# A change to a kernel

A Trainium2 kernel in raw Bass. Each change is traced through the code before it is run; then its result is given, and at the end why.

## The inputs

The reference program's inputs, by name, type and shape:

~~~text
x: float32 [128, 64, 1024]
itok_B_8_3872: int32 [128]
L0_cond_log_dt: float32 [64]
L0_cond_C: float32 [64, 64, 2]
L0_cond_log_A_real: float32 [64, 64]
L0_cond_A_imag: float32 [64, 64]
L0_cond_D: float32 [64]
L0_ffn_route_w: float32 [8, 1024]
L0_ffn_A: float32 [8, 16, 1024]
L0_ffn_Bw: float32 [8, 1024, 16]
~~~

## The kernel

This version passes the check below. Parts that the changes do not touch are left out, as marked.

~~~python
import concourse.bass as bass
import numpy as np
from concourse import mybir
from contextlib import ExitStack
F32 = mybir.dt.float32
F32R = mybir.dt.float32r
I32 = mybir.dt.int32
ALU = mybir.AluOpType
ACT = mybir.ActivationFunctionType
AX = mybir.AxisListType
P = 128
ROUND = 12582912.0
TURN = 6.283185
def conv_ffn_kernel(nc, x, lens, log_dt, Cw, log_A_real, A_imag, D, route_w, Aw, Bw, out):
    B, H, L = x.shape
    N = A_imag.shape[1]
    E, R, _ = Aw.shape
    ER = E * R
    NB = L // P
    NE = NB // 2
    Q = 2 * P
    NS = NE - 1
    NW = ER + E
    HALF = L // 2
# ... lines 25 to 27 left out
    with ctx:
        def sb(name, shape, dt=F32):
            return ctx.enter_context(nc.sbuf_tensor(name, shape, dt))
        def bank(name):
            return ctx.enter_context(nc.psum_tensor(name, [P, 512], F32))
        def sem(name):
            return ctx.enter_context(nc.semaphore(name))
        ident = sb("ident", [P, P])
        twin = sb("twin", [P, P])
        egrid = sb("egrid", [P, Q])
# ... lines 38 to 55 left out
        V, VH, VL, RHO = range(4)
# ... lines 57 to 61 left out
        RHO_PARTS = [(0, H // 8), (H // 8, 3 * H // 8), (H // 2, H // 2)]
# ... lines 63 to 80 left out
        cprod = sb("cprod", [H, 2, 2, N])
        Craw = sb("Craw", [H, 2, N])
        CA = sb("CA", [H, 2, N])
        warm = sb("warm", [P, 1])
        phase = sb("phase", [H, 2, N])
        rr = sb("rr", [H, 2 * N])
        er = sb("er", [H, 2 * N])
        sine = sb("sine", [H, 2, N])
        sine_half = sb("sine_half", [H, 2, N])
        cm1 = sb("cm1", [H, 2, N])
        xt = [sb(f"xt{s}", [P, L]) for s in range(4)]
        Xhi = [sb(f"Xhi{s}", [P, 2, HALF], F32R) for s in range(2)]
        Xlo = [sb(f"Xlo{s}", [P, 2, HALF], F32R) for s in range(2)]
        xeven = sb("xeven", [P, HALF])
        turns_h = [sb(f"turns_h{s}", [P, Q]) for s in range(2)]
        turns_t = [sb(f"turns_t{s}", [P, Q]) for s in range(2)]
        whole = [sb(f"whole{s}", [P, Q]) for s in range(2)]
        frac1 = [sb(f"frac1_{s}", [P, Q]) for s in range(2)]
        frac2 = sb("frac2", [P, Q])
        fraction = [sb(f"fraction{s}", [P, Q]) for s in range(2)]
        wave = [sb(f"wave_{s}", [P, Q]) for s in range(2)]
        wave1 = sb("wave1", [P, Q])
        Grev = [sb(f"Grev{s}", [P, Q]) for s in range(2)]
        Ghi = [sb(f"Ghi{s}", [P, Q], F32R) for s in range(4)]
        Glo = [sb(f"Glo{s}", [P, Q], F32R) for s in range(4)]
        Mx = [sb(f"Mx{s}", [P, P + 1]) for s in range(2)]
        kcol = [sb(f"kcol{s}", [P, 2]) for s in range(2)]
        Bhi = [sb(f"Bhi{s}", [P, 2, P], F32R) for s in range(2)]
        Blo = [sb(f"Blo{s}", [P, 2, P], F32R) for s in range(2)]
        Traw = [sb(f"Traw{s}", [P, Q]) for s in range(2)]
        Thi = [sb(f"Thi{s}", [P, 2, P], F32R) for s in range(2)]
        Tlo = [sb(f"Tlo{s}", [P, 2, P], F32R) for s in range(2)]
        Sf = [sb(f"Sf{s}", [P, NS * P]) for s in range(2)]
        brought = sb("brought", [P, P])
        Shi = [sb(f"Shi{s}", [P, NS * P], F32R) for s in range(2)]
        Slo = [sb(f"Slo{s}", [P, NS * P], F32R) for s in range(2)]
        Y = sb("Y", [P, 2, NE, P])
        top = sb("top", [P, 1])
        rank = sb("rank", [P, E])
        best = sb("best", [P, 1])
        gate = sb("gate", [P, E])
        wh = sb("wh", [P, ER])
        whi = [sb(f"whi{s}", [P, P], F32R) for s in range(2)]
        wlo = [sb(f"wlo{s}", [P, P], F32R) for s in range(2)]
        ost = [sb(f"ost{s}", [P, L]) for s in range(2)]
        kdram = nc.dram_tensor("kdram", [2, P + Q], F32, kind="Internal").ap()
        psX = [bank("psXe"), bank("psXo")]
        psY = [bank("psYe"), bank("psYo")]
        psS = bank("psS")
        psZ = bank("psZ")
        psO = [bank("psO0"), bank("psO1")]
        psB = psO[0][:, :].rearrange("p (j w) -> p j w", j=2)[:, :, 0:P + 1]
        psWh = psZ[:, 256:256 + P]
        in_logs = sem("in_logs")
        in_par = sem("in_par")
        in_len = sem("in_len")
        in_D = sem("in_D")
        in_rw = sem("in_rw")
        in_A = sem("in_A")
        in_B = sem("in_B")
        pad_done = sem("pad_done")
        consts = sem("consts")
        cols_set = sem("cols_set")
        zero_row = sem("zero_row")
        v_set = sem("v_set")
        phases_done = sem("phases_done")
        sines_done = sem("sines_done")
        pack1_done = sem("pack1_done")
        pack2_done = sem("pack2_done")
        exps_set = sem("exps_set")
        den_set = sem("den_set")
        rden_set = sem("rden_set")
        ca_set = sem("ca_set")
        g_set = sem("g_set")
        tabs_turned = sem("tabs_turned")
        tab_done = sem("tab_done")
        rho_done = sem("rho_done")
        mag_done = sem("mag_done")
        mask_done = sem("mask_done")
        w_turned = sem("w_turned")
        w_done = sem("w_done")
        b_turned = sem("b_turned")
        bhi_set = sem("bhi_set")
        blo_set = sem("blo_set")
        x_in = [sem(f"x_in{s}") for s in range(4)]
        k_out = [sem(f"k_out{s}") for s in range(2)]
        t_in = [sem(f"t_in{s}") for s in range(2)]
        o_out = [sem(f"o_out{s}") for s in range(2)]
        turns_done = sem("turns_done")
        whole_done = sem("whole_done")
        frac1_done = sem("frac1_done")
        frac2_done = sem("frac2_done")
        frac_done = sem("frac_done")
        wave_done = sem("wave_done")
        wave1_done = sem("wave1_done")
        grev_done = sem("grev_done")
        ghi_done = sem("ghi_done")
        glo_done = sem("glo_done")
        mx_done = sem("mx_done")
        b_mm = sem("b_mm")
        kcol_done = sem("kcol_done")
        bhi_done = sem("bhi_done")
        blo_done = sem("blo_done")
        thi_done = sem("thi_done")
        tlo_done = sem("tlo_done")
        xt_done = sem("xt_done")
        xhi_done = sem("xhi_done")
        xeven_done = sem("xeven_done")
        xlo_even = sem("xlo_even")
        xlo_odd = sem("xlo_odd")
        s_mm = sem("s_mm")
        s0_copied = sem("s0_copied")
        brought_done = sem("brought_done")
        s_carried = sem("s_carried")
        shi_done = sem("shi_done")
        slo_done = sem("slo_done")
        y_mm = sem("y_mm")
        y_masked = sem("y_masked")
        z_mm = sem("z_mm")
        top_done = sem("top_done")
        rank_done = sem("rank_done")
        best_done = sem("best_done")
        gate_done = sem("gate_done")
        wh_done = sem("wh_done")
        wh_turned = sem("wh_turned")
        whi_done = sem("whi_done")
        wlo_done = sem("wlo_done")
        up_mm = sem("up_mm")
        added = sem("added")
        block = ctx.enter_context(nc.Block())
        class Head:
            def __init__(self, n):
                self.n = n
                self.half = n // 2
                self.quarter = n // 4
                self.s2 = n % 2
                self.s4 = n % 4
                self.there = 0 <= n < H
        def is_head(h, *numbers):
            return h.n in numbers
        def exponents(eng, start, n):
            heads = slice(start, start + n)
            eng.tensor_tensor(rho16[:, heads, :],
                              tab1[:, RHO, heads].rearrange("p (h a) -> p h a", a=1).to_broadcast([P, n, G16]),
                              grid16[:, :].rearrange("p (a g) -> p a g", a=1).to_broadcast([P, n, G16]),
                              ALU.mult).then_inc(rho_done, 1)
        def need(eng, s, count):
            if count > 0:
                eng.wait_ge(s, count)
        def run_steps(step):
            for i in range(H + 1):
                step(lambda d, i=i: Head(i + d))
        def col(t, h):
            return t[:, h.n:h.n + 1]
        def eo(t, j):
            return t[:, j, :]
        @block.sync
        def _(sp):
            sp.dma_start(logs[:, 0:N], log_A_real).then_inc(in_logs, 16)
            sp.dma_start(A_im[:, :], A_imag).then_inc(in_par, 16)
            sp.dma_start(C_nat[:, :, :], Cw).then_inc(in_par, 16)
            def head_rows(t, h):
                return bass.AP(t.tensor, h.n * L, [[H * L, P], [1, L]])
            def load_x(h):
                need(sp, added, (h.n - 3) * 2)
                sp.dma_start(xt[h.s4][:, :], head_rows(x, h)).then_inc(x_in[h.s4], 16)
            def turn_kernel(h):
                need(sp, thi_done, h.n - 1)
                need(sp, tlo_done, h.n - 1)
                need(sp, kcol_done, h.n * 2 + 2)
                with nc.allow_non_contiguous_dma(reason="a column of numbers"):
                    sp.dma_start(bass.AP(kdram.tensor, h.s2 * (P + Q), [[1, P], [P, 2], [1, 1]]),
                                 kcol[h.s2][:, :].rearrange("p (j a) -> p j a", a=1)).then_inc(k_out[h.s2], 16)
                need(sp, k_out[h.s2], h.half * 16 + 16)
                sp.dma_start(Traw[h.s2][:, :],
                             bass.AP(kdram.tensor, h.s2 * (P + Q), [[1, P], [1, Q]])
                             ).then_inc(t_in[h.s2], 16)
            def store_half(h, j):
                need(sp, added, h.n * 2 + j + 1)
                half = slice(j * 512, (j + 1) * 512)
                sp.dma_start(bass.AP(out.tensor, h.n * L + j * 512, [[H * L, P], [1, 512]]),
                             ost[h.s2][:, half]).then_inc(o_out[h.s2], 16)
            def store(h):
                need(sp, added, h.n * 2 + 2)
                sp.dma_start(head_rows(out, h), ost[h.s2][:, :]).then_inc(o_out[h.s2], 16)
            def step(head):
                if head(2).there:
                    load_x(head(2))
                    turn_kernel(head(2))
                if head(-1).there and not is_head(head(-1), H - 1):
                    store(head(-1))
            load_x(Head(0))
            sp.dma_start(A_nat[:, :], Aw.rearrange("e r d -> (e r) d")).then_inc(in_A, 16)
            sp.dma_start(route_nat[:, :], route_w).then_inc(in_rw, 16)
            sp.wait_ge(zero_row, 2)
            sp.dma_start(Dcol[P - 1:P, :], D.rearrange("(a h) -> a h", a=1)).then_inc(in_D, 16)
            for s in range(2):
                sp.dma_start(kdram[s:s + 1, Q:Q + P], zeros[:, :]).then_inc(pad_done, 16)
            with nc.allow_non_contiguous_dma(reason="expert rows of 16"):
                for e in range(E):
                    sp.dma_start(B_nat[:, :, e * R:(e + 1) * R],
                                 Bw[e].rearrange("(j p) r -> p j r", p=P)).then_inc(in_B, 16)
            sp.dma_start(lens_i[:, :], lens.partition_broadcast(P)).then_inc(in_len, 16)
            load_x(Head(1))
            sp.wait_ge(pad_done, 32)
            for n in range(2):
                turn_kernel(Head(n))
            run_steps(step)
            for j in range(2):
                store_half(Head(H - 1), j)
            for s in range(2):
                sp.wait_ge(o_out[s], 16 * (H // 2 + s))
                sp.wait_ge(k_out[s], 16 * (H // 2))
                sp.wait_ge(t_in[s], 16 * (H // 2))
        @block.gpsimd
        def _(pool):
            pool.memset(zeros[:, :], 0.0).then_inc(zero_row, 1)
            pool.memset(Dcol[:, :], 0.0).then_inc(zero_row, 1)
            pool.memset(ident[:, :], 0.0).then_inc(consts, 1)
            pool.memset(twin[:, :], 0.0).then_inc(consts, 1)
            pool.iota(egrid[:, :], pattern=[[-1, Q]], base=Q - 1, channel_multiplier=0,
                      allow_small_or_imprecise_dtypes=True).then_inc(consts, 1)
            pool.iota(grid16[:, :], pattern=[[-1, G16]], base=G16 - 1, channel_multiplier=0,
                      allow_small_or_imprecise_dtypes=True).then_inc(consts, 1)
            pool.iota(desc[:, :], pattern=[[-1, E]], base=E, channel_multiplier=0,
                      allow_small_or_imprecise_dtypes=True).then_inc(consts, 1)
            pool.iota(posn[:, :], pattern=[[P, NB]], base=0, channel_multiplier=1,
                      allow_small_or_imprecise_dtypes=True).then_inc(consts, 1)
            pool.wait_ge(consts, 6)
            pool.affine_select(out=ident[:, :], in_=ident[:, :], compare_op=ALU.not_equal, fill=1.0,
                               base=0, pattern=[[-1, P]], channel_multiplier=1).then_inc(consts, 1)
            pool.affine_select(out=twin[:, :], in_=twin[:, :], compare_op=ALU.not_equal, fill=1.0,
                               base=N, pattern=[[-1, P]], channel_multiplier=1).then_inc(consts, 1)
            pool.wait_ge(consts, 8)
# ... lines 315 to 321 left out
            def over(t):
                return t.rearrange("h (a n) -> h a n", a=1).to_broadcast([H, 2, N])
            pool.wait_ge(in_par, 32)
            pool.tensor_tensor(sq[:, 1, :], Ai, Ai, ALU.mult).then_inc(g_set, 1)
# ... lines 326 to 340 left out
            def turn_parts(h):
                need(pool, whole_done, h.n + 1)
                need(pool, frac2_done, h.n - 1)
                pool.tensor_tensor(frac1[h.s2][:, :], whole[h.s2][:, :], turns_h[h.s2][:, :],
                                   ALU.subtract).then_inc(frac1_done, 1)
# ... lines 346 to 362 left out
            def g_lo(h):
                need(pool, ghi_done, h.n + 1)
                need(pool, y_mm, (h.n - 3) * 2)
                pool.tensor_tensor(Glo[h.s4][:, :], Grev[h.s2][:, ::-1], Ghi[h.s4][:, :].bitcast(F32),
                                   ALU.subtract).then_inc(glo_done, 1)
            def t_lo(h):
                need(pool, thi_done, h.n + 1)
                need(pool, y_mm, (h.n - 1) * 2)
                pool.tensor_tensor(Tlo[h.s2][:, :, :].rearrange("p a b -> p (a b)"), Traw[h.s2][:, ::-1],
                                   Thi[h.s2][:, :, :].rearrange("p a b -> p (a b)").bitcast(F32),
                                   ALU.subtract).then_inc(tlo_done, 1)
            def x_lo(h):
                need(pool, xeven_done, h.n + 1)
                need(pool, y_mm, (h.n - 1) * 2)
                pool.tensor_tensor(Xlo[h.s2][:, 0, :], xeven[:, :], Xhi[h.s2][:, 0, :].bitcast(F32),
                                   ALU.subtract).then_inc(xlo_even, 1)
            def s_lo(h):
                need(pool, shi_done, h.n + 1)
                need(pool, y_mm, (h.n - 1) * 2)
                pool.tensor_tensor(Slo[h.s2][:, :], Sf[h.s2][:, :], Shi[h.s2][:, :].bitcast(F32),
                                   ALU.subtract).then_inc(slo_done, 1)
            def step(head):
                if head(0).there and not is_head(head(0), 0):
                    s_lo(head(0))
                if head(1).there:
                    x_lo(head(1))
                if head(3).there:
                    g_table(head(3))
                if head(1).there:
                    t_lo(head(1))
                if head(3).there:
                    g_lo(head(3))
                if head(4).there:
                    turn_parts(head(4))
            first = [Head(n) for n in range(4)]
            turn_parts(first[0])
            x_lo(first[0])
# ... lines 400 to 413 left out
        def _(act):
            with nc.allow_non_contiguous_dma(reason="64 numbers"):
                act.dma_start(logs[:, N:N + 1], log_dt.rearrange("(h a) -> h a", a=1)).then_inc(in_logs, 16)
            act.wait_ge(cols_set, 2)
            act.activation(warm[:, :], quarter[:, :], ACT.Sin)
            def turns(h):
                need(act, frac1_done, h.n - 1)
                need(act, whole_done, h.n - 1)
                act.activation(turns_h[h.s2][:, :], egrid[:, :], ACT.Identity,
                               scale=col(tab1[:, VH, :], h), bias=quarter[:, :]).then_inc(turns_done, 1)
                act.activation(turns_t[h.s2][:, :], egrid[:, :], ACT.Identity,
                               scale=col(tab1[:, V, :], h), bias=quarter[:, :]).then_inc(turns_done, 1)
            def sines(h):
                need(act, frac_done, h.n + 1)
                need(act, wave1_done, h.n - 1)
                act.activation(wave[h.s2][:, :], fraction[h.s2][:, :], ACT.Sin, scale=TURN).then_inc(wave_done, 1)
            def g_hi(h):
                need(act, grev_done, h.n + 1)
                need(act, y_mm, (h.n - 3) * 2)
                act.activation(Ghi[h.s4][:, :], Grev[h.s2][:, ::-1], ACT.Copy).then_inc(ghi_done, 1)
            def m_matrix(h):
                need(act, b_mm, h.n - 1)
                for j, table in enumerate((M0, M1)):
                    act.activation(Mx[h.s2][:, j * N:(j + 1) * N], twin[:, j * N:(j + 1) * N], ACT.Copy,
                                   scale=col(tab2[:, table, :], h)).then_inc(mx_done, 1)
                act.activation(Mx[h.s2][:, P:P + 1], col(tab2[:, CK, :], h), ACT.Copy).then_inc(mx_done, 1)
            def b_hi(h):
                need(act, b_mm, h.n + 1)
                need(act, k_out[h.s2], h.half * 16)
                act.activation(kcol[h.s2][:, 0:1], psB[:, 0, P:P + 1], ACT.Copy).then_inc(kcol_done, 1)
                act.activation(kcol[h.s2][:, 1:2], psB[:, 1, P:P + 1], ACT.Identity,
                               bias=Dcol[:, h.n:h.n + 1]).then_inc(kcol_done, 1)
                need(act, s_mm, h.n - 1)
                act.activation(Bhi[h.s2][:, :, :], psB[:, :, 0:P], ACT.Copy).then_inc(bhi_done, 1)
            def t_hi(h):
                need(act, t_in[h.s2], h.half * 16 + 16)
                need(act, y_mm, (h.n - 1) * 2)
                act.activation(Thi[h.s2][:, :, :].rearrange("p a b -> p (a b)"), Traw[h.s2][:, ::-1],
                               ACT.Copy).then_inc(thi_done, 1)
            def x_hi(h, j):
                need(act, xt_done, h.n * 2 + j + 1)
                need(act, y_mm, (h.n - 1) * 2)
                act.activation(eo(Xhi[h.s2], j), psX[j][:, :], ACT.Copy).then_inc(xhi_done, 1)
            def x_even(h):
                need(act, xlo_even, h.n)
                act.activation(xeven[:, :], psX[0][:, :], ACT.Copy).then_inc(xeven_done, 1)
            def first_state(h):
                need(act, s_mm, h.n + 1)
                need(act, shi_done, h.n - 1)
                need(act, slo_done, h.n - 1)
                act.activation(Sf[h.s2][:, 0:P], psS[:, 0:P], ACT.Copy).then_inc(s0_copied, 1)
            def s_hi(h):
                need(act, s_carried, h.n * 2 + 2)
                need(act, y_mm, (h.n - 1) * 2)
                act.activation(Shi[h.s2][:, :], Sf[h.s2][:, :], ACT.Copy).then_inc(shi_done, 1)
            def w_hi(h):
                need(act, wh_turned, h.n + 1)
                need(act, up_mm, (h.n - 1) * 2)
                act.activation(whi[h.s2][:, :], psWh, ACT.Copy).then_inc(whi_done, 1)
            def step(head):
                if head(0).there and not is_head(head(0), 0):
                    first_state(head(0))
                if head(4).there:
                    turns(head(4))
                if head(3).there:
                    m_matrix(head(3))
                if head(1).there and not is_head(head(0), 0):
                    x_hi(head(1), 0)
                    x_hi(head(1), 1)
                if head(0).there and not is_head(head(0), 0):
                    s_hi(head(0))
                if head(1).there and not is_head(head(0), 0):
                    x_even(head(1))
                if head(2).there:
                    b_hi(head(2))
                if head(3).there:
                    sines(head(3))
                if head(1).there:
                    t_hi(head(1))
                if head(-1).there:
                    w_hi(head(-1))
                if head(3).there:
                    g_hi(head(3))
            first = [Head(n) for n in range(4)]
            x_hi(first[0], 0)
            x_hi(first[0], 1)
            x_even(first[0])
            act.wait_ge(tabs_turned, 1)
            act.activation(tab1[:, :, :], psY[0][:, 0:4 * H].rearrange("p (t h) -> p t h", h=H),
                           ACT.Copy).then_inc(tab_done, 1)
            act.wait_ge(phases_done, 1)
            act.activation(sine[:, :, :], phase[:, :, :], ACT.Sin, scale=TURN).then_inc(sines_done, 1)
            act.activation(sine_half[:, :, :], phase[:, :, :], ACT.Sin, scale=TURN / 2).then_inc(sines_done, 1)
            act.wait_ge(consts, 10)
            act.wait_ge(tab_done, 1)
            turns(first[0])
            act.wait_ge(rho_done, 3)
            act.activation(magP[:, :, :], rho16[:, :, :], ACT.Exp, scale=float(G16)).then_inc(mag_done, 1)
            act.activation(magQ[:, :, :], rho16[:, :, :], ACT.Exp).then_inc(mag_done, 1)
            sines(first[0])
            act.wait_ge(tabs_turned, 2)
            act.activation(tab2[:, :, :], psY[1][:, 0:5 * H].rearrange("p (t h) -> p t h", h=H),
                           ACT.Copy).then_inc(tab_done, 1)
            act.wait_ge(tab_done, 2)
            m_matrix(first[0])
            turns(first[1])
            m_matrix(first[1])
            act.wait_ge(in_D, 16)
            b_hi(first[0])
            sines(first[1])
            turns(first[2])
            g_hi(first[0])
            b_hi(first[1])
            g_hi(first[1])
            for j in range(2):
                act.wait_ge(b_turned, j + 1)
                act.activation(Bw_hi[:, j * 512:(j + 1) * 512], psY[j][:, :],
                               ACT.Copy).then_inc(bhi_set, 1)
            t_hi(first[0])
            first_state(first[0])
            sines(first[2])
            m_matrix(first[2])
            x_hi(first[1], 0)
            x_hi(first[1], 1)
            x_even(first[1])
            turns(first[3])
            s_hi(first[0])
            g_hi(first[2])
            run_steps(step)
        @block.vector
        def _(dve):
            count = [0]
            def link(ins, but=0):
                count[0] += 1
                ins.then_inc(v_set, 1)
                dve.wait_ge(v_set, count[0] - but)
            TS, TT, STT = dve.tensor_scalar, dve.tensor_tensor, dve.scalar_tensor_tensor
            LOG2E, LN2_HI, LN2_LO = 1.4426950408889634, 0.693359375, -2.12194440e-4
            TAYLOR = (1 / 720, 1 / 120, 1 / 24, 1 / 6, 0.5, 1.0)
            def horner(p, r, c):
                return STT(p, p, c, r, ALU.add, ALU.mult)
            v, k, r, p, t = (ex[:, j, 0:N + 1] for j in range(5))
            dve.memset(quarter[0:N, :], -0.25).then_inc(cols_set, 1)
            dve.memset(quarter[N:P, :], 0.0).then_inc(cols_set, 1)
            dve.wait_ge(in_logs, 32)
            link(TS(v, logs[:, :], 88.0, -87.0, ALU.min, ALU.max))
            link(TS(k, v, LOG2E, ROUND, ALU.mult, ALU.add))
            link(TS(k, k, ROUND, None, ALU.subtract))
# ... lines 562 to 586 left out
            link(TS(V0, w[:, :], inv, None, ALU.mult), 1)
            link(TS(v, rr[:, :], 88.0, -87.0, ALU.min, ALU.max), 1)
            link(dve.tensor_copy(w12[:, :], w[:, :]), 1)
            link(TS(k, v, LOG2E, ROUND, ALU.mult, ALU.add), 1)
# ... lines 591 to 619 left out
            link(TS(t.bitcast(I32), t.bitcast(I32), 23, None, ALU.logical_shift_left), 1)
            TS(phase[:, :, :], phase[:, :, :], 0.5, -0.5, ALU.min, ALU.max).then_inc(phases_done, 1)
            dve.wait_ge(v_set, count[0])
            link(STT(er[:, :], p, 1.0, t, ALU.add, ALU.mult), 1)
# ... lines 624 to 631 left out
            def over(t):
                return t.rearrange("h (a n) -> h a n", a=1).to_broadcast([H, 2, N])
            def whole_turns(h):
                need(dve, turns_done, h.n * 2 + 2)
                need(dve, frac1_done, h.n - 1)
                dve.tensor_scalar(whole[h.s2][:, :], turns_t[h.s2][:, :], ROUND, ROUND,
                                  ALU.add, ALU.subtract).then_inc(whole_done, 1)
            def fractions(h):
                need(dve, frac1_done, h.n + 1)
                need(dve, frac_done, h.n)
                dve.scalar_tensor_tensor(frac2[:, :], egrid[:, :], col(tab1[:, VL, :], h), frac1[h.s2][:, :],
                                         ALU.mult, ALU.add).then_inc(frac2_done, 1)
            def clamp(h):
                need(dve, frac2_done, h.n + 1)
                need(dve, wave_done, h.n - 1)
                dve.tensor_scalar(fraction[h.s2][:, :], frac2[:, :], -0.5, 0.5,
                                  ALU.max, ALU.min).then_inc(frac_done, 1)
            def x_lo(h):
                need(dve, xhi_done, h.n * 2 + 2)
                need(dve, y_mm, (h.n - 1) * 2)
                dve.tensor_tensor(eo(Xlo[h.s2], 1), psX[1][:, :], eo(Xhi[h.s2], 1).bitcast(F32),
                                  ALU.subtract).then_inc(xlo_odd, 1)
            def largest(h):
                need(dve, z_mm, h.n + 1)
                need(dve, gate_done, h.n)
                dve.reduce_max(top[:, :], psZ[:, 0:E], axis=AX.X).then_inc(top_done, 1)
            def first_largest(h):
                need(dve, top_done, h.n + 1)
                dve.scalar_tensor_tensor(rank[:, :], psZ[:, 0:E], top[:, :], desc[:, :],
                                         ALU.is_equal, ALU.mult).then_inc(rank_done, 1)
            def first_best(h):
                need(dve, rank_done, h.n + 1)
                dve.reduce_max(best[:, :], rank[:, :], axis=AX.X).then_inc(best_done, 1)
            def gates(h):
                need(dve, best_done, h.n + 1)
                need(dve, wh_done, h.n)
                dve.tensor_scalar(gate[:, :], rank[:, :], best[:, :], top[:, :],
                                  ALU.is_equal, ALU.mult).then_inc(gate_done, 1)
            def gated(h):
                need(dve, gate_done, h.n + 1)
                need(dve, wh_turned, h.n)
                dve.tensor_tensor(wh[:, :].rearrange("p (e r) -> p e r", r=R),
                                  psZ[:, E:NW].rearrange("p (e r) -> p e r", r=R),
                                  gate[:, :].rearrange("p (e a) -> p e a", a=1)
                                  .to_broadcast([P, E, R]), ALU.mult).then_inc(wh_done, 1)
            def carry(h):
                need(dve, s0_copied, h.n + 1)
                for j in range(NS - 1):
                    need(dve, s_carried, h.n * 2 + j)
                    old, new = slice(j * P, (j + 1) * P), slice((j + 1) * P, (j + 2) * P)
                    for to, fr in ((slice(0, N), slice(N, P)), (slice(N, P), slice(0, N))):
                        dve.scalar_tensor_tensor(brought[to, :], Sf[h.s2][fr, old],
                                                 tab2[fr, BR, h.n:h.n + 1], psS[to, new],
                                                 ALU.mult, ALU.add).then_inc(brought_done, 1)
                    need(dve, brought_done, h.n * 4 + j * 2 + 2)
                    dve.scalar_tensor_tensor(Sf[h.s2][:, new], Sf[h.s2][:, old], col(tab2[:, LR, :], h),
                                             brought[:, :], ALU.mult, ALU.add).then_inc(s_carried, 1)
            def b_lo(h):
                need(dve, bhi_done, h.n + 1)
                need(dve, s_mm, h.n - 1)
                dve.tensor_tensor(Blo[h.s2][:, :, :], psB[:, :, 0:P], Bhi[h.s2][:, :, :].bitcast(F32),
                                  ALU.subtract).then_inc(blo_done, 1)
            def w_lo(h):
                need(dve, whi_done, h.n + 1)
                need(dve, up_mm, (h.n - 1) * 2)
                dve.tensor_tensor(wlo[h.s2][:, :], psWh, whi[h.s2][:, :].bitcast(F32),
                                  ALU.subtract).then_inc(wlo_done, 1)
            def cut(h, j):
                need(dve, y_mm, h.n * 2 + j + 1)
                need(dve, z_mm, h.n)
                dve.tensor_tensor(Y[:, j, :, :].rearrange("p a b -> p (a b)"), psY[j][:, :],
                                  mask[:, j, :, :].rearrange("p a b -> p (a b)"),
                                  ALU.mult).then_inc(y_masked, 1)
            def add(h, j):
                need(dve, up_mm, h.n * 2 + j + 1)
                need(dve, x_in[h.s4], h.quarter * 16 + 16)
                need(dve, o_out[h.s2], h.half * 16)
                half = slice(j * 512, (j + 1) * 512)
                dve.tensor_tensor(ost[h.s2][:, half], psO[j][:, :], xt[h.s4][:, half],
                                  ALU.add).then_inc(added, 1)
            def step(head):
                if head(0).there:
                    carry(head(0))
                if is_head(head(0), 0):
                    whole_turns(head(3))
                    x_lo(head(1))
                if head(-1).there:
                    largest(head(-1))
                if head(3).there:
                    fractions(head(3))
                if head(-1).there:
                    first_largest(head(-1))
                if head(3).there:
                    clamp(head(3))
                if head(-1).there:
                    first_best(head(-1))
                    gates(head(-1))
                    gated(head(-1))
                if head(1).there and not is_head(head(0), 0):
                    x_lo(head(1))
                if head(2).there:
                    b_lo(head(2))
                if head(-1).there:
                    w_lo(head(-1))
                if head(4).there:
                    whole_turns(head(4))
                if head(0).there:
                    cut(head(0), 0)
                    cut(head(0), 1)
                if head(-1).there:
                    add(head(-1), 0)
                    add(head(-1), 1)
            first = [Head(n) for n in range(4)]
            dve.wait_ge(v_set, count[0])
            dve.wait_ge(sines_done, 2)
# ... lines 747 to 773 left out
            dve.wait_ge(w_turned, 1)
            dve.tensor_copy(Wt[:, 0:4, E:NW], psZ[:, :].rearrange("p (c w) -> p c w", w=P)).then_inc(w_done, 1)
            dve.tensor_copy(Wt[:, 4:8, E:NW], psO[1][:, :].rearrange("p (c w) -> p c w", w=P)).then_inc(w_done, 1)
            dve.tensor_copy(Wt[:, :, 0:E], psS[:, 0:NB * E].rearrange("p (c w) -> p c w", w=E)).then_inc(w_done, 1)
# ... lines 778 to 781 left out
            for c in range(NB):
                TS(mask[:, c % 2, c // 2, :], lens_f[:, :], posn[:, c:c + 1], None,
                   ALU.is_gt).then_inc(mask_done, 1)
            b_lo(first[1])
            fractions(first[2])
            clamp(first[2])
            for j in range(2):
                dve.wait_ge(bhi_set, j + 1)
                TT(Bw_lo[:, j * 512:(j + 1) * 512], psY[j][:, :],
                   Bw_hi[:, j * 512:(j + 1) * 512].bitcast(F32), ALU.subtract).then_inc(blo_set, 1)
            dve.wait_ge(mask_done, NB)
            dve.wait_ge(tab_done, 2)
            run_steps(step)
        @block.tensor
        def _(pe):
            def three(dst, pairs, first, last):
                n = 3 * len(pairs)
                i = 0
                for (ah, al), (bh, bl) in pairs:
                    for a, b in ((ah, bh), (ah, bl), (al, bh)):
                        mm = pe.matmul(dst, a, b, start=first and i == 0, stop=last and i == n - 1,
                                       skip_group_check=True)
                        i += 1
                return mm
            def turn_x(h, j):
                need(pe, x_in[h.s4], h.quarter * 16 + 16)
                need(pe, *((xlo_odd, h.n) if j else (xeven_done, h.n)))
                for c in range(NE):
                    at = (2 * c + j) * P
                    last = pe.transpose(psX[j][:, c * P:(c + 1) * P], xt[h.s4][:, at:at + P], ident[:, :])
                last.then_inc(xt_done, 1)
            def project(h, j):
                need(pe, y_masked, h.n * 2 + j + 1)
                if j == 0:
                    need(pe, wlo_done, h.n)
                for c in range(NE):
                    last = pe.matmul(psZ[:, 0:NW], Y[:, j, c, :], Wt[:, 2 * c + j, :],
                                     start=(j == 0 and c == 0), stop=(j == 1 and c == NE - 1),
                                     skip_group_check=True)
                if j == 1:
                    last.then_inc(z_mm, 1)
            def bring(h):
                need(pe, xhi_done, h.n * 2 + 2)
                need(pe, xlo_even, h.n + 1)
                need(pe, xlo_odd, h.n + 1)
                need(pe, bhi_done, h.n + 1)
                need(pe, blo_done, h.n + 1)
                need(pe, s_carried, h.n * 2)
                w = NS * P
                three(psS[:, 0:w],
                      [((Bhi[h.s2][:, j, :], Blo[h.s2][:, j, :]), (Xhi[h.s2][:, j, 0:w], Xlo[h.s2][:, j, 0:w]))
                       for j in range(2)], True, True).then_inc(s_mm, 1)
            def inputs(h):
                need(pe, added, (h.n - 3) * 2 - 1)
                need(pe, blo_done, h.n)
                need(pe, mx_done, h.n * 3 + 3)
                need(pe, grev_done, h.n + 1)
                for j in range(2):
                    last = pe.matmul(psB[:, j, :], Grev[h.s2][:, j * P:(j + 1) * P],
                                     Mx[h.s2][:, :], start=True, stop=True, skip_group_check=True)
                last.then_inc(b_mm, 1)
            def within(h, j):
                need(pe, thi_done, h.n + 1)
                need(pe, tlo_done, h.n + 1)
                T = [(Thi[h.s2][:, j, :], Tlo[h.s2][:, j, :]) for j in range(2)]
                X = [(Xhi[h.s2][:, j, :], Xlo[h.s2][:, j, :]) for j in range(2)]
                if is_head(h, 0):
                    pe.wait_ge(blo_set, j + 1)
                need(pe, y_masked, h.n * 2 - 1 + j)
                three(psY[j][:, :], [(T[0], X[j])] + [(T[1], X[0])] * j, True, False)
            def from_states(h):
                need(pe, shi_done, h.n + 1)
                need(pe, slo_done, h.n + 1)
                need(pe, glo_done, h.n + 1)
                for j in range(2):
                    G = tuple(g[h.s4][:, j * P:(j + 1) * P] for g in (Ghi, Glo))
                    three(psY[j][:, P:512], [(G, (Shi[h.s2][:, :], Slo[h.s2][:, :]))],
                          False, True).then_inc(y_mm, 1)
            def turn_wh(h):
                need(pe, wh_done, h.n + 1)
                need(pe, wlo_done, h.n)
                pe.transpose(psWh, wh[:, :], ident[:, :]).then_inc(wh_turned, 1)
            def up(h, ahead):
                need(pe, whi_done, h.n + 1)
                need(pe, wlo_done, h.n + 1)
                if ahead.there:
                    need(pe, blo_done, ahead.n + 1)
                for j in range(2):
                    need(pe, added, h.n * 2 - 1 + j)
                    half = slice(j * 512, (j + 1) * 512)
                    three(psO[j][:, :], [((whi[h.s2][:, :], wlo[h.s2][:, :]),
                                          (Bw_hi[:, half], Bw_lo[:, half]))],
                          True, True).then_inc(up_mm, 1)
            def step(head):
                if head(0).there:
                    bring(head(0))
                if head(-1).there:
                    project(head(-1), 0)
                    project(head(-1), 1)
                if head(1).there:
                    turn_x(head(1), 0)
                    turn_x(head(1), 1)
                if head(2).there and not is_head(head(0), 0):
                    inputs(head(2))
                if head(0).there:
                    within(head(0), 0)
                    within(head(0), 1)
                if is_head(head(0), 0):
                    inputs(head(2))
                if head(-1).there:
                    turn_wh(head(-1))
                if head(0).there:
                    from_states(head(0))
                if head(-1).there:
                    up(head(-1), head(2))
            def turn_tables(pack, bank_, n):
                for t in range(n):
                    last = pe.transpose(bank_[:, t * H:(t + 1) * H],
                                        pack[:, t, :, :].rearrange("h a n -> h (a n)"), ident[0:H, 0:H])
                last.then_inc(tabs_turned, 1)
            first = [Head(n) for n in range(2)]
            pe.wait_ge(consts, 10)
            turn_x(first[0], 0)
            turn_x(first[0], 1)
            pe.wait_ge(pack1_done, 1)
            turn_tables(pack1, psY[0], 4)
            pe.wait_ge(in_A, 16)
            pe.wait_ge(in_rw, 16)
            for c in range(NB):
                cols = slice((c % 4) * P, (c % 4 + 1) * P)
                pe.transpose((psO[1] if c // 4 else psZ)[:, cols], A_nat[:, c * P:(c + 1) * P], ident[:, :])
            for c in range(NB):
                last = pe.transpose(psS[:, c * E:(c + 1) * E], route_nat[:, c * P:(c + 1) * P],
                                    ident[0:E, 0:E])
            last.then_inc(w_turned, 1)
            pe.wait_ge(pack2_done, 2)
            turn_tables(pack2, psY[1], 5)
            inputs(first[0])
            pe.wait_ge(in_B, 16 * E)
            for c in range(NB):
                cols = slice((c % 4) * P, (c % 4 + 1) * P)
                if c % 4 == 0:
                    pe.wait_ge(tab_done, c // 4 + 1)
                last = pe.transpose(psY[c // 4][:, cols], B_nat[:, c, :], ident[:, :])
                if c % 4 == 3:
                    last.then_inc(b_turned, 1)
            inputs(first[1])
            pe.wait_ge(w_done, 3)
            run_steps(step)
_INS = ['x', 'itok_B_8_3872', 'L0_cond_log_dt', 'L0_cond_C', 'L0_cond_log_A_real', 'L0_cond_A_imag',
        'L0_cond_D', 'L0_ffn_route_w', 'L0_ffn_A', 'L0_ffn_Bw']
def kernel(**inputs):
    import numpy as _np
    import concourse.bacc as _bacc
    from concourse import mybir as _mybir
    from concourse.bass_utils import run_bass_kernel_spmd as _run
    nc = _bacc.Bacc("TRN2", target_bir_lowering=False, num_devices=1)
    arrays, args = {}, []
    for name in _INS:
        a = _np.ascontiguousarray(inputs[name])
        arrays[f"in_{name}_dram"] = a
        args.append(nc.dram_tensor(f"in_{name}_dram", a.shape, _mybir.dt.from_np(a.dtype), kind="ExternalInput").ap())
    shape = inputs['x'].shape
    args.append(nc.dram_tensor("out_0_dram", shape, _mybir.dt.float32, kind="ExternalOutput").ap())
    conv_ffn_kernel(nc, *args)
    r = _run(nc, [arrays], core_ids=[0])
    return r.results[0]["out_0_dram"]
~~~

## The check

Each version is built for the chip and then run in the instruction-level simulator with its race detector on. The run must end, and the outputs must be finite and agree with the reference within bounds. A version can fail by a data race, a semaphore race, a deadlock, NaN or inf, wrong values, a read of memory that it has not written, or a refusal by the build. The simulator fills memory that was never written with NaN and refuses most reads of bytes that still belong to an earlier tile.

## Change 1, to the kernel above

~~~diff
--- before.py
+++ after.py
@@ -105,6 +105,7 @@
         Glo = [sb(f"Glo{s}", [P, Q], F32R) for s in range(4)]
         Mx = [sb(f"Mx{s}", [P, P + 1]) for s in range(2)]
         kcol = [sb(f"kcol{s}", [P, 2]) for s in range(2)]
+        krow = [sb(f"krow{s}", [2, P]) for s in range(2)]
         Bhi = [sb(f"Bhi{s}", [P, 2, P], F32R) for s in range(2)]
         Blo = [sb(f"Blo{s}", [P, 2, P], F32R) for s in range(2)]
         Traw = [sb(f"Traw{s}", [P, Q]) for s in range(2)]
@@ -131,6 +132,8 @@
         psO = [bank("psO0"), bank("psO1")]
         psB = psO[0][:, :].rearrange("p (j w) -> p j w", j=2)[:, :, 0:P + 1]
         psWh = psZ[:, 256:256 + P]
+        def psK(h):
+            return psX[h.n][0:2, 0:P] if h.n < 2 else psZ[0:2, 384:384 + P]
         in_logs = sem("in_logs")
         in_par = sem("in_par")
         in_len = sem("in_len")
@@ -179,6 +182,8 @@
         mx_done = sem("mx_done")
         b_mm = sem("b_mm")
         kcol_done = sem("kcol_done")
+        k_turned = sem("k_turned")
+        krow_done = sem("krow_done")
         bhi_done = sem("bhi_done")
         blo_done = sem("blo_done")
         thi_done = sem("thi_done")
@@ -244,13 +249,14 @@
             def load_x(h):
                 need(sp, added, (h.n - 3) * 2)
                 sp.dma_start(xt[h.s4][:, :], head_rows(x, h)).then_inc(x_in[h.s4], 16)
-            def turn_kernel(h):
+            def write_kernel(h):
+                need(sp, krow_done, h.n + 1)
+                need(sp, t_in[h.s2], h.half * 16)
+                sp.dma_start(bass.AP(kdram.tensor, h.s2 * (P + Q), [[P, 2], [1, P]]),
+                             krow[h.s2][:, :]).then_inc(k_out[h.s2], 16)
+            def skew_kernel(h):
                 need(sp, thi_done, h.n - 1)
                 need(sp, tlo_done, h.n - 1)
-                need(sp, kcol_done, h.n * 2 + 2)
-                with nc.allow_non_contiguous_dma(reason="a column of numbers"):
-                    sp.dma_start(bass.AP(kdram.tensor, h.s2 * (P + Q), [[1, P], [P, 2], [1, 1]]),
-                                 kcol[h.s2][:, :].rearrange("p (j a) -> p j a", a=1)).then_inc(k_out[h.s2], 16)
                 need(sp, k_out[h.s2], h.half * 16 + 16)
                 sp.dma_start(Traw[h.s2][:, :],
                              bass.AP(kdram.tensor, h.s2 * (P + Q), [[1, P], [1, Q]])
@@ -266,7 +272,8 @@
             def step(head):
                 if head(2).there:
                     load_x(head(2))
-                    turn_kernel(head(2))
+                    write_kernel(head(2))
+                    skew_kernel(head(2))
                 if head(-1).there and not is_head(head(-1), H - 1):
                     store(head(-1))
             load_x(Head(0))
@@ -284,7 +291,8 @@
             load_x(Head(1))
             sp.wait_ge(pad_done, 32)
             for n in range(2):
-                turn_kernel(Head(n))
+                write_kernel(Head(n))
+                skew_kernel(Head(n))
             run_steps(step)
             for j in range(2):
                 store_half(Head(H - 1), j)
@@ -439,12 +447,17 @@
                 act.activation(Mx[h.s2][:, P:P + 1], col(tab2[:, CK, :], h), ACT.Copy).then_inc(mx_done, 1)
             def b_hi(h):
                 need(act, b_mm, h.n + 1)
-                need(act, k_out[h.s2], h.half * 16)
+                need(act, k_turned, h.n - 1)
                 act.activation(kcol[h.s2][:, 0:1], psB[:, 0, P:P + 1], ACT.Copy).then_inc(kcol_done, 1)
                 act.activation(kcol[h.s2][:, 1:2], psB[:, 1, P:P + 1], ACT.Identity,
                                bias=Dcol[:, h.n:h.n + 1]).then_inc(kcol_done, 1)
                 need(act, s_mm, h.n - 1)
                 act.activation(Bhi[h.s2][:, :, :], psB[:, :, 0:P], ACT.Copy).then_inc(bhi_done, 1)
+            def k_row(h):
+                need(act, k_turned, h.n + 1)
+                need(act, wh_turned, h.n - 2)
+                need(act, k_out[h.s2], h.half * 16)
+                act.activation(krow[h.s2][:, :], psK(h), ACT.Copy).then_inc(krow_done, 1)
             def t_hi(h):
                 need(act, t_in[h.s2], h.half * 16 + 16)
                 need(act, y_mm, (h.n - 1) * 2)
@@ -488,6 +501,8 @@
                     b_hi(head(2))
                 if head(3).there:
                     sines(head(3))
+                if head(2).there:
+                    k_row(head(2))
                 if head(1).there:
                     t_hi(head(1))
                 if head(-1).there:
@@ -520,10 +535,12 @@
             m_matrix(first[1])
             act.wait_ge(in_D, 16)
             b_hi(first[0])
+            k_row(first[0])
             sines(first[1])
             turns(first[2])
             g_hi(first[0])
             b_hi(first[1])
+            k_row(first[1])
             g_hi(first[1])
             for j in range(2):
                 act.wait_ge(b_turned, j + 1)
@@ -806,6 +823,8 @@
             def turn_x(h, j):
                 need(pe, x_in[h.s4], h.quarter * 16 + 16)
                 need(pe, *((xlo_odd, h.n) if j else (xeven_done, h.n)))
+                if is_head(h, 1):
+                    pe.wait_ge(krow_done, j + 1)
                 for c in range(NE):
                     at = (2 * c + j) * P
                     last = pe.transpose(psX[j][:, c * P:(c + 1) * P], xt[h.s4][:, at:at + P], ident[:, :])
@@ -814,6 +833,7 @@
                 need(pe, y_masked, h.n * 2 + j + 1)
                 if j == 0:
                     need(pe, wlo_done, h.n)
+                    need(pe, krow_done, min(h.n + 3, H))
                 for c in range(NE):
                     last = pe.matmul(psZ[:, 0:NW], Y[:, j, c, :], Wt[:, 2 * c + j, :],
                                      start=(j == 0 and c == 0), stop=(j == 1 and c == NE - 1),
@@ -840,6 +860,14 @@
                     last = pe.matmul(psB[:, j, :], Grev[h.s2][:, j * P:(j + 1) * P],
                                      Mx[h.s2][:, :], start=True, stop=True, skip_group_check=True)
                 last.then_inc(b_mm, 1)
+            def turn_k(h):
+                need(pe, kcol_done, h.n * 2 + 2)
+                need(pe, krow_done, h.n)
+                if h.n < 2:
+                    need(pe, *((xlo_odd, 1) if h.n else (xeven_done, 1)))
+                need(pe, wh_done, h.n - 2)
+                need(pe, wlo_done, h.n - 3)
+                pe.transpose(psK(h), kcol[h.s2][:, :], ident[:, :]).then_inc(k_turned, 1)
             def within(h, j):
                 need(pe, thi_done, h.n + 1)
                 need(pe, tlo_done, h.n + 1)
@@ -888,6 +916,8 @@
                     within(head(0), 1)
                 if is_head(head(0), 0):
                     inputs(head(2))
+                if head(2).there:
+                    turn_k(head(2))
                 if head(-1).there:
                     turn_wh(head(-1))
                 if head(0).there:
@@ -917,6 +947,7 @@
             pe.wait_ge(pack2_done, 2)
             turn_tables(pack2, psY[1], 5)
             inputs(first[0])
+            turn_k(first[0])
             pe.wait_ge(in_B, 16 * E)
             for c in range(NB):
                 cols = slice((c % 4) * P, (c % 4 + 1) * P)
@@ -926,6 +957,7 @@
                 if c % 4 == 3:
                     last.then_inc(b_turned, 1)
             inputs(first[1])
+            turn_k(first[1])
             pe.wait_ge(w_done, 3)
             run_steps(step)
 _INS = ['x', 'itok_B_8_3872', 'L0_cond_log_dt', 'L0_cond_C', 'L0_cond_log_A_real', 'L0_cond_A_imag',
~~~

### Trace

1. The hunks, in order.
- SBUF `krow[s]`, shape [2, 128], fp32, two slots.
- `psK(h)`: `psX[h.n][0:2, 0:P]` for heads 0 and 1, else `psZ[0:2, 384:512]`.
- Semaphores `k_turned`, `krow_done`.
- SP: `turn_kernel` splits into `write_kernel` (krow to kdram; waits `krow_done`, `t_in`) and `skew_kernel` (waits `thi_done`, `tlo_done`, `k_out`); both call sites follow.
- ACT: `b_hi` waits `k_turned >= n-1` in place of `k_out`; new `k_row` copies psK to krow, in `step` and in the prologue after each `b_hi`.
- PE: `turn_x` of head 1 waits `krow_done >= j+1`; `project` waits `krow_done >= min(n+3, H)`; new `turn_k` transposes kcol into psK, in `step` before `turn_wh` and in the prologue after each `inputs`.

2. Values and legality. The old DMA put `kcol[p, j]` at `p + 128*j`. The transpose gives `psK[j, p] = kcol[p, j]`, and `[[P, 2], [1, P]]` writes row j at `128*j + p`. The addresses agree, and the pad at `Q:Q+P` is untouched. The transpose input is [128, 2] fp32 with the full `ident`, as the partition count requires; the output starts at partition 0 and spans 128 columns. In `psZ`, columns 384:512 miss `0:NW` (ER + E, with ER = 128 from `wh` transposed into `psWh`) and `256:384`.

3. Does the prologue deadlock? PE order: `turn_x(0)`, `turn_tables` of `pack1`, weight transposes, `turn_tables` of `pack2`, `inputs(0)`, `turn_k(0)`, B transposes, `inputs(1)`, `turn_k(1)`.
- `turn_k(0)` needs `kcol_done >= 2` from `b_hi(0)`, which needs `b_mm >= 1`, and `xeven_done >= 1` from the early `x_even(0)`. ACT reaches `b_hi(0)` needing only `tabs_turned >= 2`, given before `inputs(0)`.
- `k_row(0)` needs `k_turned >= 1`, met. ACT waits on `b_turned` only after `k_row(1)`, and PE gives it before `inputs(1)`.
- `turn_k(1)` needs `kcol_done >= 4`, `krow_done >= 1` and `xlo_odd >= 1`. DVE's `x_lo` for head 0 lies in lines left out; its place cannot be read. `b_lo(first[1])` needs `bhi_done >= 2`, which precedes `k_row(1)`, so it does not depend on `turn_k(1)`.
- SP `write_kernel(0)` and `(1)` wait `krow_done` 1 and 2; ACT's `t_hi(0)` comes after `k_row(1)`. No cycle in the printed lines.

4. Banks `psX` for heads 0 and 1. Readers of `psX[0]` for head 0 are `x_hi(0,0)` and `x_even(0)`. `turn_k(0)` waits `xeven_done >= 1`. `x_hi(0,0)` is covered by `kcol_done >= 2`, an increment later on ACT's FIFO queue. `psX[1]` is read by `x_hi(0,1)` and DVE `x_lo(0)`, which itself waits `xhi_done >= 2`; `xlo_odd >= 1` covers both. The next writer, `turn_x(1, j)`, waits `krow_done >= j+1`, so `k_row(j)` has finished reading.

5. Steady order, step i. PE: `project(i-1)`, `turn_x(i+1)`, `inputs(i+2)`, `within(i)`, `turn_k(i+2)`, `turn_wh(i-1)`, `from_states(i)`, `up(i-1)`. ACT: `b_hi(i+2)`, `sines`, `k_row(i+2)`, `t_hi(i+1)`, `w_hi(i-1)`.
- `k_row(i+2)` needs `k_turned >= i+3` and `wh_turned >= i`, that is `turn_wh(i-1)` in PE step i.
- Before these, PE runs `within(i)`, needing `thi_done >= i+1` from ACT step i-1 and `tlo_done >= i+1` from Pool step i-1. `within(i,1)` needs `y_masked >= 2i` from DVE step i-1.
- `turn_k(i+2)` needs `wh_done >= i`, from `gated(i-1)` in DVE step i. Ahead of it DVE needs `s0_copied` (ACT's first item), `z_mm >= i`, `frac1_done >= i+4` (Pool step i-1), `wave_done >= i+2` (ACT step i-2's `sines`). None waits on `k_row(i+2)`.
- `project(i-1)` needs `krow_done >= i+2`, which is `k_row(i+1)` in ACT step i-1.
- Step 0: ACT's prologue `x_hi(1, j)` needs `turn_x(1, j)`, which needs `krow_done` 1 and 2, both earlier on ACT. `inputs(2)` follows `within(0)`, then `turn_k(2)` needs `kcol_done >= 6` from `b_hi(2)`, reached after `s_hi(0)` and `g_hi(2)`. Those need `bring(0)`, DVE's `carry(0)` and Pool, none placed after `turn_k(2)` on PE. Pool's prologue and g_table are partly left out.
- Last trips: `k_row(H-1)` runs at i = H-3, so `krow_done` ends at H; `min(h.n + 3, H)` keeps `project(H-2)` and `project(H-1)` at H.

6. Bank `psZ`. The Trainium skill, "PSUM — Partial Sum Buffer", warns that two engines in one bank and quadrant collide even on disjoint columns, reads included. Partitions 0:2 share quadrant 0 with all other users. Step i = 5, so `turn_k(7)` and `k_row(7)`:
- DVE reads of head 4 (`largest`, `first_largest`, `gated`): `wh_done >= 5` orders them before `turn_k(7)`.
- `w_lo(3)`: `wlo_done >= 4` is `h.n - 3`, and it implies `w_hi(3)`.
- `k_row(6)`: `krow_done >= 7`.
- `turn_wh(4)` against `k_row(7)`: `wh_turned >= 5` holds the read until the write ends.
- `w_lo(4)` on DVE against `k_row(7)`: it waits `whi_done >= 5`, and `w_hi(4)` follows `k_row(7)` on ACT's FIFO queue.
- `project(5)` waits `krow_done >= 8`, and `largest(5)` waits `z_mm >= 6`.
- Written-bits: the project group for head 4 closes before `turn_k(7)`, and the next opens with `start=True`.

7. First use, `turn_k(2)` in step 0: `wh_done` and `wlo_done` counts are not positive. Earlier users are the A transposes and the DVE copy into `Wt`; `pe.wait_ge(w_done, 3)` precedes `run_steps`. `project(0)` in step 1 waits `krow_done >= 3`, covering `k_row(2)`. For `k_row(2)`, no `turn_wh` runs in step 0; `turn_wh(0)` follows `project(0)`.

8. SBUF and DRAM reuse.
- `kcol[s2]`: `b_hi(7)` waits `k_turned >= 6`, so `turn_k(5)` has read slot 1. `turn_k(7)` waits `kcol_done >= 16`.
- `krow[s2]`: `k_row(7)` waits `k_out[1] >= 48`, the DMAs of heads 1, 3, 5. The write for head 7 needs `krow_done >= 8`, so the count cannot pass 48 before the wait.
- kdram: `write_kernel(7)` waits `t_in[1] >= 48`, the skew read of head 5; `skew_kernel(7)` waits `k_out[1] >= 64`. The removed `kcol_done` wait is replaced by `krow_done`.
- `Traw`: the `thi_done` and `tlo_done` waits remain before its write.

9. Semaphores. `k_turned` and `krow_done` each have one incrementing engine. A DMA's increment is preceded on SP by a wait for the previous full count: `skew_kernel(5)` waited `k_out[1] >= 48` before `write_kernel(7)` issues, and `write_kernel(7)` waits `t_in[1] >= 48` before `skew_kernel(7)`. `t_hi(5)`'s wait for 48 precedes the next increment through `thi_done >= 6`. The final counts `16 * (H // 2)` are unchanged.

10. Forecast. No printed line yields a certain fault. The riskiest new access is `k_row`'s read of bank `psZ` beside `turn_wh`'s write, closed by `need(act, wh_turned, h.n - 2)`, with `need(pe, krow_done, min(h.n + 3, H))` on the other side. The remaining risks are the unseen place of DVE's `x_lo(0)` and orderings resting on ACT's queue. The version is expected to pass.

Verdict before the run: it passes the check (chance of passing: 80 in 100).

### Result

The version passed the check. It also gave the right result on a Trainium2 chip.

## Why change 1 passed

A near version failed with a data race:

~~~text
PsumBankConflict: PSUM bank conflict (core 0): Activation READ(psZ) and the earlier PE WRITE(psZ) both use PSUM bank 5, partitions 0-31, and nothing orders them: the earlier instruction is PE instruction #114 and engine Activation is only synchronized with PE instructions through #113.
Prior Instruction I-9005 :  PE Matmult wait:S[wh_done]>=1 out=[dt.float32@psZ_set+256:[[512, 128], [1, 128]]] in=[dt.float32@ident_set:[[128, 128], [1, 128]], dt.float32@wh_set:[[128, 128], [1, 128]]] start_tensor_calc=True stop_tensor_calc=True is_transpose=True tile_size=(128, 128) tile_position=(0, 0)  update:S[wh_turned]++1
[cut]
~~~

From that version to this one:

~~~diff
--- before.py
+++ after.py
@@ -456,4 +456,5 @@
             def k_row(h):
                 need(act, k_turned, h.n + 1)
+                need(act, wh_turned, h.n - 2)
                 need(act, k_out[h.s2], h.half * 16)
                 act.activation(krow[h.s2][:, :], psK(h), ACT.Copy).then_inc(krow_done, 1)
~~~

The tightest place is bank `psZ`. From head 2 on, `k_row` reads `psZ[0:2, 384:384 + P]` on ScalarE, and from head 3 on PE issues `turn_wh`, which writes `psWh = psZ[:, 256:256 + P]`, directly after `turn_k`. The columns are disjoint. The deciding rule is in the Trainium skill, "PSUM — Partial Sum Buffer": two engines on one bank and 32-partition quadrant collide whatever their columns. The message agrees, naming bank 5, partitions 0-31.

The message's prior instruction waits on `wh_done>=1` and increments `wh_turned`, so it is `turn_wh` of head 0, in PE step 1. The message as printed gives the reader only as an Activation read of `psZ`. It is `k_row`, since the only line that differs is in `k_row`; the head is likely 3, whose wait `k_turned >= 4` reaches only `turn_k` of head 3. That fits "synchronized with PE instructions through #113" against the write at #114.

`need(act, wh_turned, h.n - 2)` gives `wh_turned >= 1` for head 3, which holds the read until that write completes. On the other side, `need(pe, krow_done, min(h.n + 3, H))` holds `project` of head 1 at `krow_done >= 4`, until the read ends. The other ScalarE reader of the bank, `w_hi`, already waited on `wh_turned` in the passing kernel.

This version was right on a chip. The near version on a chip: not run.

The trace in hindsight. Step 6 decided it: it treated `psZ` by bank and quadrant and closed `turn_wh(4)` against `k_row(7)` with `wh_turned >= 5`. Step 10 named that line.

Step 3 is false in "needing only `tabs_turned >= 2`". Before `b_hi(0)`, ACT also waits on `cols_set`, `xt_done`, `phases_done`, `consts`, `tab_done`, `rho_done`, `frac_done` and `in_D`.

Step 3 rested on left-out lines for DVE's `x_lo(0)`, and step 5 for Pool's prologue and `g_table`. The run ended, so no cycle lies there. Step 5's PE order leaves out `bring(i)`, which opens the step; its waits are on work of earlier steps, not on `k_row(i+2)`. Step 2 inferred ER = 128 from the transpose. Steps 4 and 6 leaned on ACT's queue order, which the race detector accepted.

To carry over. When a change puts a new tenant into spare columns of a used PSUM bank, check each new read against every other engine's access to that bank and quadrant. That includes the TensorE write issued just after the reader's own producer, which the producer's semaphore does not cover.
